# A change to a kernel

A Trainium2 kernel in raw Bass. Each change is traced through the code before it is run; then its result is given, and at the end why.

## The inputs

From the reference program:

~~~python
kernel_name = 'mk_gnn_resnorm_d4_gnn_r8_07f14a'
~~~

The reference program's inputs, by name, type and shape:

~~~text
x: float32 [12500, 64]
src: int32 [200000]
dst: int32 [200000]
edge_weight: float32 [200000]
edge_weight1: float32 [200000, 1]
L0_gnn_W1: float32 [64, 128]
L0_gnn_b1: float32 [128]
L0_gnn_W2: float32 [128, 64]
L0_gnn_b2: float32 [64]
L0_gnn_W3: float32 [64, 128]
L0_gnn_b3: float32 [128]
L0_gnn_W4: float32 [128, 64]
L0_gnn_b4: float32 [64]
L1_gnn_W1: float32 [128, 128]
L1_gnn_b1: float32 [128]
L1_gnn_Wt: float32 [1, 128]
L1_gnn_bt: float32 [128]
L1_gnn_W2: float32 [128, 128]
L1_gnn_b2: float32 [128]
L2_gnn_W1: float32 [64, 64]
L2_gnn_b1: float32 [64]
L2_gnn_W2: float32 [64, 64]
L2_gnn_b2: float32 [64]
L2_gnn_Wl: float32 [64, 64]
L2_gnn_bl: float32 [64]
L3_gnn_W1: float32 [3, 64, 64]
L3_gnn_b1: float32 [3, 64]
L3_gnn_gamma: float32 [3, 64]
L3_gnn_beta: float32 [3, 64]
L3_gnn_W2: float32 [3, 64, 64]
L3_gnn_b2: float32 [3, 64]
~~~

## The kernel

This version passes the check below. Parts that the changes do not touch are left out, as marked.

~~~python
from contextlib import ExitStack
import concourse.bass as bass
from concourse import mybir
ALU = mybir.AluOpType
ACT = mybir.ActivationFunctionType
AX = mybir.AxisListType
F32 = mybir.dt.float32
BF16 = mybir.dt.bfloat16
I32 = mybir.dt.int32
U32 = mybir.dt.uint32
P = 128
N = 12500
E = 200000
F = 64
H = 128
J = -(-N // P)
NPAD = J * P
U = 14
S = 4
T = -(-E // (P * S * U)) * S * U
G = T // U
EPAD = T * P
PAD_NODE = NPAD - 1
C = 7
NC = J // C
U1 = 8
K1 = 4
G1 = T // U1
TURNS = G // S
PARTS = [7, 4, 2, 1]
PART_OF = [q for q, n in enumerate(PARTS) for _ in range(n)]
TURNS1 = G1 // 2
CTURNS = NC // 2
CW = C * P // 2
KIND = ["wide", "narrow", "wide_skip", "residual", "conv", "conv_out", "gin", "gin", "gin"]
PHASES = len(KIND)
LN_AFTER = {3: 1, 5: 3, 8: 4}
ZERO_ROW = EPAD
ZERO_PHASES = (1, 2)
ZW = T * H // (G * len(ZERO_PHASES))
BN_PARTS = 25
BN_LEN = N // BN_PARTS
LN_EPS = 1e-5
BN_EPS = 1e-5
assert U % 2 == 0
assert sum(PARTS) == U
assert BN_PARTS * BN_LEN == N and BN_LEN <= 512
assert NC * C == J and NC % 2 == 0 and G % S == 0 and S % 2 == 0 and G1 % 2 == 0 and G1 * U1 == T and PAD_NODE >= N
assert U1 % K1 == 0 and G == NC * 2 * S and K1 == S
assert ZW * G * len(ZERO_PHASES) == T * H and ZW <= C * H
class Tally:
    def __init__(self, sem):
        self.sem, self.base, self.n = sem, 0, 0
    def up(self, ins, by=1):
        ins.then_inc(self.sem, by)
        self.n += by
        return ins
    def value(self):
        return self.base + self.n
    def enter(self, i, per_turn):
        self.start, self.per_turn = self.base + self.n, per_turn
        self.base, self.n = self.start + i * per_turn, 0
    def leave(self, turns):
        assert self.n == self.per_turn, (self.n, self.per_turn)
        self.base, self.n = self.start + turns * self.per_turn, 0
def gnn_program(nc, x_nodes, src_cols, dst_cols, weight_cols, time_cols, src_row, first_row, before, weights, out):
    with ExitStack() as ctx:
        def sb(name, shape, dt=F32):
            return ctx.enter_context(nc.sbuf_tensor(name, shape, dt))[:]
        def psum(name, shape):
            return ctx.enter_context(nc.psum_tensor(name, shape, F32))[:]
        def sem(name):
            return ctx.enter_context(nc.semaphore(name))
        table = nc.dram_tensor("table", (NPAD, F), F32).ap()
        partial = nc.dram_tensor("partial", (EPAD + P, F), F32).ap()
        table_v = table.rearrange("(p j) f -> p (j f)", p=P)
        partial_v = partial[0:EPAD, :].rearrange("(p t) f -> p (t f)", p=P)
        table_s = nc.dram_tensor("table_s", (NPAD, H), F32).ap()
        table_t = nc.dram_tensor("table_t", (NPAD, H), F32).ap()
        fill_t = nc.dram_tensor("fill_t", (EPAD, H), F32).ap()
        fill_v = fill_t.rearrange("(p t) f -> p (t f)", p=P)
        partial1 = nc.dram_tensor("partial1", (EPAD + P, H), F32).ap()
        partial1_v = partial1[0:EPAD, :].rearrange("(p t) f -> p (t f)", p=P)
        by_src = [nc.dram_tensor("by_src%d" % u, (NPAD, H), F32).ap() for u in range(K1)]
        by_src_v = [a.rearrange("(p j) f -> p (j f)", p=P) for a in by_src]
        in_order = {"src_cols": nc.dram_tensor("sorted_src_cols", (P, T), I32).ap(),
                    "src_row": nc.dram_tensor("sorted_src_row", (T, P), I32).ap(),
                    "time_cols": nc.dram_tensor("sorted_time_cols", (P, T), F32).ap()}
        dst_line = nc.dram_tensor("sorted_dst", (P, T), I32).ap()
        moved = [nc.dram_tensor("moved%d" % d, (EPAD, 4), F32).ap() for d in range(2)]
# ... lines 91 to 94 left out
        own = sb("own", [P, J * F])
        big = sb("big", [P, NPAD])
        edge_w = sb("edge_w", [P, T])
        src_idx_pad = sb("src_idx", [P, T + S * U], U32)
        src_idx = src_idx_pad[:, 0:T]
        mask_pad = sb("mask", [P, T + S * U])
        mask = mask_pad[:, 0:T]
        mask_g = sb("mask_g", [P, S, U])
        mask1_g = sb("mask1_g", [P, 2, U1])
        t_last = sb("t_last", [P, H])
        rows = sb("rows", [P, S, U * F])
        idx = sb("idx", [P, S, U], U32)
        node_idx = sb("node_idx", [P, J + 2 * C], U32)
        node_pos = sb("node_pos", [P, J], U32)
        nidx = sb("nidx", [P, 2, C], U32)
        agg = sb("agg", [P, 2, C * F])
        z = sb("z", [P, 2, C * F])
        tmp = sb("tmp", [P, C * F])
        zT = sb("zT", [F, C * P])
        hT = sb("hT", [P, C * P])
        bent = [hT[0:F, :], zT[:]]
# ... lines 116 to 150 left out
        HOT = U * P
# ... lines 152 to 179 left out
        W = {}
# ... lines 181 to 191 left out
        deg_ready = sem("deg_ready")
        cum_ready = sem("cum_ready")
        root_ready = sem("root_ready")
        root_in = sem("root_in")
        own_ready = sem("own_ready")
        table_out = sem("table_out")
        idx_ready = sem("idx_ready")
        pool_go = sem("pool_go")
        rows_in = [[sem("rows_in%d_%d" % (s, q)) for q in range(len(PARTS))] for s in range(S)]
        summed = sem("summed")
        stored = [sem("stored%d" % s) for s in range(S)]
        carry_turned = sem("carry_turned")
        carry_in = sem("carry_in")
        carry_added = sem("carry_added")
        nidx_ready = sem("nidx_ready")
        agg_in = [sem("agg_in0"), sem("agg_in1")]
        z_ready = sem("z_ready")
        z_turned = sem("z_turned")
        zT_ready = sem("zT_ready")
# ... lines 211 to 246 left out
        MATS = {0: (W["W1"][0], W["b1"][0], W["W2"][0]), 2: (W["W3"][0], W["b3"][0], W["W4"][0])}
# ... lines 248 to 251 left out
        TURNED = sorted(MATS)
        AHEAD = {"wide": 2, "wide_skip": 1, "conv": 2, "conv_out": 2}
        AHEAD_TWO = [k for k in TURNED if AHEAD.get(KIND[k]) == 2]
        HT_EXTRA = {k: NC * max(0, k - 6) for k in TURNED}
        LOADS = [(x_cur[:], x_nodes), (dst_i, dst_cols), (src_i, src_cols), (edge_w, weight_cols), (before_c, before),
                 (first_b, first_row.partition_broadcast(P))]
        for name, (t, ap, kind) in W.items():
            LOADS.append((t[:], ap.partition_broadcast(P) if kind == "row" else ap))
        def if_unsorted(eng):
            eng.wait_ge(flag_ready, 1)
            return eng.If(eng.value_load(sort_flag[0:1, 0:1], min_val=0, max_val=1) > 0)
        @block.sync
        def _(sp):
            for dst, source in LOADS:
                sp.dma_start(dst, source).then_inc(inputs_in, 16)
            for name, source in (("src_cols", src_cols), ("src_row", src_row), ("time_cols", time_cols)):
                sp.dma_start(in_order[name], source).then_inc(copies_in, 16)
            with if_unsorted(sp):
                sp.dma_start(time_i, time_cols).then_inc(cols_in, 16)
                for d in range(2):
                    sp.wait_ge(edge_moved, 16 * T * (d + 1))
                    by_edge = "(t p) q -> p t q" if d == 0 else "(p t) q -> p t q"
                    sp.dma_start(edges, moved[d].rearrange(by_edge, p=P)).then_inc(edges_in, 16)
                sp.wait_ge(unpacked, 1)
# ... lines 276 to 280 left out
                    sp.dma_start(dst_line, dst_i).then_inc(lines_out, 16)
                    sp.wait_ge(lines_out, 64)
                    sp.dma_start(before_c[1:P, :], dst_line[0:P - 1, T - 1:T]).then_inc(again_in, 16)
                    sp.dma_start(first_b, dst_line[:, 0].partition_broadcast(P)).then_inc(again_in, 16)
            sp.wait_ge(zero_made, 1)
            sp.dma_start(partial[EPAD:EPAD + P, :], zeros[:, 0:F]).then_inc(zero_in, 16)
            sp.dma_start(partial1[EPAD:EPAD + P, :], zeros[:, 0:H]).then_inc(zero_in, 16)
            for s in range(S):
                sp.sem_inc(stored[s], 16)
            def store_table(k):
                with sp.Fori(0, NC) as c:
                    sp.wait_ge(own_ready, c + NC * k + 1)
                    sp.dma_start(table_v[:, bass.ds(c * (C * F), C * F)], own[:, bass.ds(c * (C * F), C * F)]).then_inc(table_out, 16)
            def layer1():
                for h in range(2):
                    sp.sem_inc(s_out[h], 16)
                with sp.Fori(0, CTURNS) as i:
                    for h in range(2):
                        c = i * 2 + h
                        at = bass.ds(c * (C * H), C * H)
                        sp.wait_ge(new_s_ready, c + 1)
                        sp.dma_start(table_s.rearrange("(p j) f -> p (j f)", p=P)[:, at], new_s[:, h]).then_inc(s_out[h], 16)
                        sp.wait_ge(new_t_ready, c + 1)
                        sp.dma_start(table_t.rearrange("(p j) f -> p (j f)", p=P)[:, at], new_t[:, h]).then_inc(t_saved[h], 16)
                for h in range(2):
                    sp.wait_ge(s_out[h], 16 * CTURNS + 16)
                    sp.wait_ge(t_saved[h], 16 * CTURNS)
                    sp.wait_ge(t_out[h], 16 * C * CTURNS)
                sp.wait_ge(copies_in, 48)
                for h in range(2):
                    sp.sem_inc(stored1[h], 16)
                def load_group(m, h):
                    at = bass.ds(m * U1, U1)
                    sp.wait_ge(edge_free1, m + 1)
                    sp.dma_start(time_c[:, h, :], in_order["time_cols"][:, at]).then_inc(edge_in[h], 16)
                    sp.dma_start(src_c[:, h, :], in_order["src_cols"][:, at]).then_inc(edge_in[h], 16)
                    sp.dma_start(src_b[:, h, :], in_order["src_row"].rearrange("t p -> (t p)")[bass.ds(m * (U1 * P), U1 * P)]
                                 .partition_broadcast(P)).then_inc(edge_in[h], 16)
                    sp.dma_start(rows_t[:, h], fill_v[:, bass.ds(m * W1G, W1G)]).then_inc(edge_in[h], 16)
                def store_group(m, h):
                    sp.wait_ge(summed1, m + 1)
                    sp.dma_start(partial1_v[:, bass.ds(m * W1G, W1G)], sums1[:, h]).then_inc(stored1[h], 16)
                for h in range(2):
                    load_group(h, h)
                with sp.Fori(0, TURNS1 - 1) as i:
                    for h in range(2):
                        load_group(i * 2 + (h + 2), h)
                        store_group(i * 2 + h, h)
                for h in range(2):
                    store_group(2 * (TURNS1 - 1) + h, h)
                for h in range(2):
                    sp.wait_ge(stored1[h], TURNS1 * 16 + 16)
                for u in range(K1):
                    sp.wait_ge(added[u], 16 * U1 // K1 * G1)
                with sp.Fori(0, CTURNS) as i:
                    for h in range(2):
                        c = i * 2 + h
                        sp.wait_ge(parts_free, c + 1)
                        for u in range(K1):
                            sp.dma_start(both_parts[:, h, u, :], by_src_v[u][:, bass.ds(c * (C * H), C * H)]).then_inc(parts_in[h], 16)
            for k in range(PHASES):
                if k == 4:
                    layer1()
                store_table(k)
                each = 2 * S
                with sp.Fori(0, G // each) as i:
                    for q in range(each):
                        n = i * each + q
                        s = q % S
                        sp.wait_ge(summed, n + (G * k + S + 1))
                        sp.dma_start(partial_v[:, bass.ds(n * (U * F), U * F)], rows[:, s]).then_inc(stored[s], 16)
                        if k in ZERO_PHASES:
                            sp.dma_start(fill_v[:, bass.ds((n + ZERO_PHASES.index(k) * G) * ZW, ZW)],
                                         zeros[:, 0:ZW]).then_inc(fill_zeroed, 16)
                        if k == 3 and q % 2:
                            sp.dma_start(by_src_v[q // 2][:, bass.ds(i * (C * H), C * H)], zeros[:, 0:C * H]).then_inc(zeroed, 16)
            with sp.Fori(0, NC) as c:
                at = bass.ds(c * (C * F), C * F)
                sp.wait_ge(result_ready, c + 1)
                sp.dma_start(out[:, at], x_cur[:, at]).then_inc(result_out, 16)
            sp.wait_ge(result_out, 16 * NC)
            sp.wait_ge(inputs_in, 16 * len(LOADS))
            sp.wait_ge(copies_in, 48)
            sp.wait_ge(zero_in, 32)
            sp.wait_ge(zeroed, 16 * NC * K1)
            sp.wait_ge(fill_zeroed, 16 * G * len(ZERO_PHASES))
            sp.wait_ge(table_out, 16 * NC * PHASES)
            for s in range(S):
                sp.wait_ge(stored[s], 16 * TURNS * PHASES + 16)
        @block.gpsimd
        def _(pool):
# ... lines 372 to 377 left out
                        pool.wait_ge(rank_ready, t + (T * d + 1))
                        pool.sem_inc(pool_go, 1)
                        pool.indirect_dma_start(
                            out=moved[d], out_offset=bass.IndirectOffsetOnAxis(ap=move_idx, axis=0),
                            in_=moving, in_offset=None).then_inc(edge_moved, 16)
                        pool.wait_ge(edge_moved, t * 16 + (16 * T * d + 16))
                        pool.sem_inc(edge_free, 1)
            def gather_edges(k):
                pool.wait_ge(table_out, 16 * NC * (k + 1))
                with pool.Fori(0, TURNS) as i:
                    for s in range(S):
                        n = (i + TURNS * k) * S + s
                        pool.wait_ge(idx_ready, n + 1)
                        pool.wait_ge(stored[s], (i + TURNS * k) * 16 + 16)
                        pool.wait_ge(summed, n + 2)
                        pool.sem_inc(pool_go, 1)
                        for u in range(U):
                            pool.indirect_dma_start(
                                out=rows[:, s, u * F:(u + 1) * F], out_offset=None, in_=table,
                                in_offset=bass.IndirectOffsetOnAxis(ap=idx[:, s, u:u + 1], axis=0),
                            ).then_inc(rows_in[s][PART_OF[u]], 16)
            def add_carries(k):
                for s in range(S):
                    pool.wait_ge(stored[s], 16 * TURNS * (k + 1) + 16)
                pool.wait_ge(zero_in, 32)
                pool.wait_ge(carry_in, k + 1)
                pool.indirect_dma_start(
                    out=partial, out_offset=bass.IndirectOffsetOnAxis(ap=carry_idx, axis=0),
                    in_=carry_rows[:, 0:F], in_offset=None, compute_op=ALU.add,
                ).then_inc(carry_added, 16)
                pool.wait_ge(carry_added, 16 * (k + 1))
            def gather_nodes(k):
                with pool.Fori(0, CTURNS) as i:
                    for h in range(2):
                        pool.wait_ge(nidx_ready, (i + (CTURNS + 1) * k) * 2 + h + 1)
                        pool.sem_inc(pool_go, 1)
                        for c in range(C):
                            pool.indirect_dma_start(
                                out=agg[:, h, c * F:(c + 1) * F], out_offset=None, in_=partial,
                                in_offset=bass.IndirectOffsetOnAxis(ap=nidx[:, h, c:c + 1], axis=0),
                            ).then_inc(agg_in[h], 16)
            def layer1():
                def gather(m, h):
                    pool.wait_ge(idx1_ready, m + 1)
                    pool.sem_inc(pool_go, 1)
                    for u in range(U1):
                        pool.indirect_dma_start(
                            out=rows_s[:, h, u * H:(u + 1) * H], out_offset=None, in_=table_s,
                            in_offset=bass.IndirectOffsetOnAxis(ap=idx1[:, h, u:u + 1], axis=0),
                        ).then_inc(rows1_in[h], 16)
# ... lines 428 to 444 left out
                def place_targets(m, h):
                    pool.wait_ge(pos_ready, m + 1)
                    pool.wait_ge(new_t_ready, m + 1)
                    pool.sem_inc(pool_go, 1)
                    for c in range(C):
                        pool.indirect_dma_start(
                            out=fill_t, out_offset=bass.IndirectOffsetOnAxis(ap=nidx[:, h, c:c + 1], axis=0),
                            in_=new_t[:, h, c * H:(c + 1) * H], in_offset=None,
                            bounds_check=EPAD - 1, oob_is_err=False,
                        ).then_inc(t_out[h], 16)
                pool.wait_ge(fill_zeroed, 16 * G * len(ZERO_PHASES))
                pool.wait_ge(zeroed, 16 * NC * K1)
                pool.sem_inc(t_free, 2)
# ... lines 458 to 510 left out
        def _(pe):
# ... lines 512 to 531 left out
            def clear(counts):
                pe.matmul(counts, zero_lo, zero_hi, start=True, stop=False, skip_group_check=True)
            def close(counts):
                return pe.matmul(counts, zero_lo, zero_hi, start=False, stop=True, skip_group_check=True)
            def count(counts, h):
                for u in range(U):
                    ins = pe.matmul(counts, hot_lo[:, h, u // 2, :, u % 2], hot_hi[:, h, u // 2, :, u % 2], start=False, stop=False, skip_group_check=True)
                return ins
# ... lines 540 to 552 left out
            def count_sources():
                clear(src_counts)
                pe.sem_inc(count_used, 2)
                with pe.Fori(0, G // 2) as i:
                    for h in range(2):
                        pe.wait_ge(count_ready, i * 2 + h + 1)
                        pe.sem_inc(pe_go, 1)
                        count(src_counts, h).then_inc(count_used, 1)
                close(src_counts).then_inc(src_counted, 1)
            def chain_carries(k):
                pe.wait_ge(summed, G * (k + 1) + S)
                pe.matmul(ps_last[:, 0, 0:F], chain, rows[:, S - 1, (U - 1) * F:U * F], start=True, stop=True).then_inc(carry_turned, 1)
            def transform_nodes(k):
                first, _, second = MATS[k]
                wide = first.shape[1]
                gin = KIND[k] == "gin"
                done = NC * TURNED.index(k)
                def turn(c, h):
                    pe.wait_ge(z_ready, c + (done + 1))
                    pe.sem_inc(pe_go, 1)
                    for b in range(C):
                        ins = pe.transpose(ps_main[0:F, b // 4, (b % 4) * P:(b % 4 + 1) * P],
                                           z[:, h, b * F:(b + 1) * F], ident[:])
                    ins.then_inc(z_turned, 1)
                def widen(c):
                    pe.wait_ge(zT_ready, c + (done + 1))
                    pe.sem_inc(pe_go, 1)
                    for b in range(2):
                        ins = pe.matmul(ps_main[0:wide, 2 + b, 0:CW], first, zT[:, b * CW:(b + 1) * CW],
                                        start=True, stop=True)
                    ins.then_inc(h_done, 1)
                def project(c, h):
                    if KIND[k] == "wide_skip":
                        pe.wait_ge(skip_ready, c + 1)
                    else:
                        pe.wait_ge(hT_ready, c + (done + HT_EXTRA[k] + 1))
                    pe.sem_inc(pe_go, 1)
                    for b in range(C):
                        ins = pe.matmul(ps_out[:, h, b * F:(b + 1) * F], hT[0:wide, b * P:(b + 1) * P], second,
                                        start=True, stop=True)
                    ins.then_inc(o_done, 1)
# ... lines 594 to 654 left out
                def merge_hidden(m, h):
                    pe.wait_ge(hid_ready, m + 1)
                    pe.wait_ge(same_ready, m + 1)
                    pe.sem_inc(pe_go, 1)
                    for u in range(U1):
                        ins = pe.matmul(ps_main[:, 2 * h + u // 4, (u % 4) * H:(u % 4 + 1) * H], same[:, h, u],
                                        hid[:, h, u * H:(u + 1) * H], start=True, stop=True)
                    ins.then_inc(group1_done, 1)
# ... lines 663 to 697 left out
                    transform_nodes(k)
                if k == 3:
                    layer1()
        @block.scalar
        def _(act):
            with if_unsorted(act):
                act.sem_inc(act_go, 1)
            act.wait_ge(root_ready, 1)
            nc.scalar.activation(dinv[:], small[:, 0], ACT.Sqrt).then_inc(root_in, 1)
            def take_carries(k):
                act.wait_ge(carry_turned, k + 1)
                nc.scalar.copy(carry_rows[:, 0:F], ps_last[:, 0, 0:F]).then_inc(carry_in, 1)
            def bend_nodes(k):
                first, bias, _ = MATS[k]
                wide = first.shape[1]
                kind = KIND[k]
                bend = ACT.Identity if kind in ("conv_out", "gin") else ACT.Relu
                done = NC * TURNED.index(k)
                def take_turned(c):
                    act.wait_ge(z_turned, c + (done + 1))
                    act.sem_inc(act_go, 1)
                    nc.scalar.copy(zT[:, 0:512], ps_main[0:F, 0])
                    nc.scalar.copy(zT[:, 512:C * P], ps_main[0:F, 1, 0:C * P - 512]).then_inc(zT_ready, 1)
                def bend_block(c):
                    act.wait_ge(h_done, c + (done + 1))
                    act.sem_inc(act_go, 1)
                    if kind != "gin":
                        for b in range(2):
                            ins = nc.scalar.activation(hT[0:wide, b * CW:(b + 1) * CW],
                                                       ps_main[0:wide, 2 + b, 0:CW], bend, bias=bias)
                    if kind in ("gin", "wide"):
                        for b in range(2):
                            ins = nc.scalar.activation(big[0:wide, bass.ds(c * (C * P) + b * CW, CW)],
                                                       ps_main[0:wide, 2 + b, 0:CW], bend, bias=bias)
                    ins.then_inc(hT_ready, 1)
                if kind == "gin":
                    with act.Fori(0, NC) as c:
                        take_turned(c)
                        bend_block(c)
                else:
                    take_turned(0)
                    with act.Fori(0, NC - 1) as c:
                        bend_block(c)
                        take_turned(c + 1)
                    bend_block(NC - 1)
                if kind == "gin":
                    act.wait_ge(bn_var, k - 5)
                    nc.scalar.activation(bn[:, 3:4], bn[:, 2:3], ACT.Sqrt).then_inc(bn_root, 1)
                    act.wait_ge(bn_ready, k - 5)
                    with act.Fori(0, CTURNS) as i:
                        for h in range(2):
                            c = i * 2 + h
                            act.wait_ge(o_done, c + (NC * TURNED.index(k) - 1))
                            act.sem_inc(act_go, 1)
                            nc.scalar.activation(bent[h], big[0:F, bass.ds(c * (C * P), C * P)], ACT.Relu,
                                                 bias=bn[:, 5:6], scale=bn[:, 4:5]).then_inc(hT_ready, 1)
            def root(n):
                act.wait_ge(ln_var, n)
                nc.scalar.activation(small[:, 3], small[:, 2], ACT.Sqrt).then_inc(ln_root, 1)
            def layer1():
                def turn_features(m):
                    act.wait_ge(x_turned, m + 1)
                    act.sem_inc(act_go, 1)
                    nc.scalar.copy(zT[:, 0:512], ps_out[0:F, 0])
                    nc.scalar.copy(zT[:, 512:C * P], ps_out[0:F, 1, 0:C * P - 512]).then_inc(xT_ready, 1)
                def take_targets(m, h):
                    act.wait_ge(st_done, m + 1)
                    act.wait_ge(t_free, m + 1)
                    act.sem_inc(act_go, 1)
                    nc.scalar.copy(new_t[:, h, 0:512], ps_main[:, 2])
                    nc.scalar.copy(new_t[:, h, 512:C * H], ps_main[:, 3, 0:C * H - 512]).then_inc(new_t_ready, 1)
                with act.Fori(0, CTURNS) as i:
                    for h in range(2):
                        turn_features(i * 2 + h)
                        take_targets(i * 2 + h, h)
                def bend_hidden(m, h):
                    act.wait_ge(time_ready, m + 1)
                    act.sem_inc(act_go, 1)
                    nc.scalar.activation(t_emb, t_emb, ACT.Silu).then_inc(t_ready, 1)
                    act.wait_ge(arg_ready, m + 1)
                    act.wait_ge(group1_done, m + 1)
                    act.sem_inc(act_go, 1)
                    nc.scalar.activation(hid[:, h], arg, ACT.Silu).then_inc(hid_ready, 1)
                def take_merged(m, h):
                    act.wait_ge(group1_done, m + 3)
                    act.wait_ge(added_free, m + 1)
                    act.sem_inc(act_go, 1)
                    nc.scalar.copy(merged[:, h, 0:512], ps_main[:, 2 * h])
                    nc.scalar.copy(merged[:, h, 512:1024], ps_main[:, 2 * h + 1]).then_inc(merged_out, 1)
                last = G1 - 1
                bend_hidden(0, 0)
                with act.Fori(0, TURNS1 - 1) as i:
                    for h in range(2):
                        bend_hidden(i * 2 + (h + 1), 1 - h)
                        take_merged(i * 2 + h, h)
                bend_hidden(last, 1)
                take_merged(last - 1, 0)
                take_merged(last, 1)
                act.wait_ge(carry1_turned, 1)
                nc.scalar.copy(carry_rows, ps_last[:, 0, 0:H]).then_inc(carry1_in, 1)
                for u in range(K1):
                    act.wait_ge(added[u], 16 * U1 // K1 * G1)
                act.sem_inc(parts_free, 2)
                with act.Fori(0, NC) as c:
                    act.wait_ge(sd_turned, c + 2)
                    for b, (start, end) in enumerate(((0, 512), (512, C * P))):
                        nc.scalar.copy(hT[:, start:end], ps_main[:, b, 0:end - start])
                        ins = nc.scalar.copy(dT[:, start:end], ps_main[:, 2 + b, 0:end - start])
                    ins.then_inc(sd_ready, 1)
            for k in range(PHASES):
                take_carries(k)
                if k in MATS:
                    bend_nodes(k)
                if k in LN_AFTER:
                    root(LN_AFTER[k])
                if k == 3:
                    layer1()
                    root(2)
        @block.vector
        def _(v):
            tt, ts = nc.vector.tensor_tensor, nc.vector.tensor_scalar
            step = v_step
            def settle():
                v.wait_ge(step.sem, step.value())
            def per_node(t, j0, n=C):
                return t[:, bass.ds(j0, n)].unsqueeze(2).to_broadcast([P, n, F])
            def split(t):
                return t.rearrange("p (j f) -> p j f", f=F)
            def sort_edges():
                def then(ins):
                    s_step.up(ins)
                    v.wait_ge(s_step.sem, s_step.value())
                def tile_hot(t):
                    v.wait_ge(digit_used, s_used[0])
                    v.sem_inc(v_go, 1)
                    then(nc.vector.tensor_copy(digit_col, digit[:, bass.ds(t, 1)]))
                    ts(digit_hot, iota_f, digit_col, None, ALU.is_equal).then_inc(digit_ready, 1)
                v.wait_ge(cols_in, 16)
                for q, source in enumerate((src_i, dst_i, edge_w, time_i)):
                    then(nc.vector.tensor_copy(edges[:, :, q], source))
                for d in range(2):
# ... lines 839 to 888 left out
            step.up(ts(upper[:], iota_f[:], part_f[:], None, ALU.is_gt))
            v.wait_ge(inputs_in, 16 * len(LOADS))
            step.up(tt(col_f[:, 1:T], dst_i[:, 1:T], dst_i[:, 0:T - 1], ALU.is_lt))
            step.up(tt(col_f[:, 0:1], dst_i[:, 0:1], before_c, ALU.is_lt))
# ... lines 893 to 898 left out
            def parts(source, lo, hi):
                step.up(ts(col_i, source, P - 1, None, ALU.bitwise_and))
                settle()
                step.up(nc.vector.tensor_copy(lo, col_i))
                settle()
                step.up(ts(col_i, source, 7, None, ALU.logical_shift_right))
                settle()
                step.up(nc.vector.tensor_copy(hi, col_i))
                settle()
            parts(dst_i, dst_lo, dst_hi)
            v.sem_inc(keys_ready, 1)
            def hot(target, key, at, width):
                shape = [P, target.shape[1], width, 2]
                return tt(target, iota_pair[:, 0:width].unsqueeze(1).to_broadcast(shape),
                          key[:, at].rearrange("p (v w) -> p v w", w=2).unsqueeze(2).to_broadcast(shape), ALU.is_equal)
# ... lines 914 to 935 left out
            for s in range(S):
                step.up(nc.vector.tensor_copy(mask_g[:, s], mask[:, s * U:(s + 1) * U]))
                nc.vector.tensor_copy(idx[:, s], src_idx[:, s * U:(s + 1) * U]).then_inc(idx_ready, 1)
            v.sem_inc(summed, S)
            v.wait_ge(counted, 1)
# ... lines 941 to 970 left out
            def make_table(kind, chunk, c):
                if kind == "scaled":
                    tt(split(own[:, chunk]), split(x_cur[:, chunk]), per_node(dinv, c * C), ALU.mult).then_inc(own_ready, 1)
                else:
                    nc.vector.tensor_copy(own[:, chunk], x_cur[:, chunk]).then_inc(own_ready, 1)
            CENTER_STEPS = 5
            def center(c):
                def on():
                    settle()
                    v.sem_inc(v_go, 1)
# ... lines 981 to 983 left out
                on()
                step.up(ts(small[:, 1][:, nodes], small[:, 0][:, nodes], 1.0 / F, None, ALU.mult))
                on()
                step.up(tt(split(own[:, at]), split(x_cur[:, at]), per_node(small[:, 1], c * C), ALU.subtract))
                on()
                step.up(tt(tmp[:], own[:, at], own[:, at], ALU.mult))
                on()
                step.up(nc.vector.tensor_reduce(small[:, 0][:, nodes], split(tmp[:]), AX.X, ALU.add))
            def add_runs(k, weighted):
                if k > 0:
                    v.wait_ge(carry_turned, k)
                step.up(nc.vector.memset(rows[:, S - 1, (U - 1) * F:U * F], 0.0))
                settle()
                with v.Fori(0, TURNS) as i:
                    step.enter(i, S * (U + 1 + weighted * len(PARTS)))
                    for s in range(S):
                        n = (i + TURNS * k) * S + s
                        if k == 0:
                            v.wait_ge(count_used, n + 1)
                            v.sem_inc(v_go, 1)
                        for u in range(U):
                            q = PART_OF[u]
                            if u == 0 or PART_OF[u - 1] != q:
                                n_in = PARTS[q]
                                v.wait_ge(rows_in[s][q], (i + TURNS * k) * (16 * n_in) + 16 * n_in)
                                v.sem_inc(v_go, 1)
                                if weighted:
                                    fresh = rows[:, s, u * F:(u + n_in) * F].rearrange("p (u f) -> p u f", f=F)
                                    weight = edge_w[:, bass.ds((i * S + s) * U + u, n_in)].unsqueeze(2).to_broadcast([P, n_in, F])
                                    step.up(tt(fresh, fresh, weight, ALU.mult))
                            before = rows[:, s, (u - 1) * F:u * F] if u else rows[:, (s - 1) % S, (U - 1) * F:U * F]
                            settle()
                            v.sem_inc(v_go, 1)
                            step.up(nc.vector.scalar_tensor_tensor(
                                rows[:, s, u * F:(u + 1) * F], before, mask_g[:, s, u:u + 1],
                                rows[:, s, u * F:(u + 1) * F], ALU.mult, ALU.add))
                            if k == 0:
                                pair, at = slice(u // 2, u // 2 + 1), bass.ds(n * U + u // 2 * 2, 2)
                                if u % 2 == 0:
                                    hot(hot_lo[:, s % 2, pair], src_lo, at, P)
                                else:
                                    ins = hot(hot_hi[:, s % 2, pair], src_hi, at, J)
                                    if u == U - 1:
                                        ins.then_inc(count_ready, 1)
                        settle()
                        v.sem_inc(summed, 1)
                        ahead = bass.ds((i * S + (s + S)) * U, U)
                        nc.vector.tensor_copy(idx[:, s], src_idx_pad[:, ahead]).then_inc(idx_ready, 1)
                        step.up(nc.vector.tensor_copy(mask_g[:, s], mask_pad[:, ahead]))
                    step.leave(TURNS)
                settle()
            def finish_nodes(k):
                kind = KIND[k]
                per = {"wide": 1, "wide_skip": 1, "narrow": 3, "residual": 5 + CENTER_STEPS, "conv": 1, "conv_out": 3 + CENTER_STEPS, "gin": 0}[kind]
                for h in range(2):
                    nc.vector.tensor_copy(nidx[:, h], node_idx[:, h * C:(h + 1) * C]).then_inc(nidx_ready, 1)
                done = NC * TURNED.index(k) if k in MATS else 0
                def take_sums(c, h, turn, free=False, first=False):
                    chunk = bass.ds(c * (C * F), C * F)
                    v.wait_ge(agg_in[h], (turn + CTURNS * k) * (16 * C) + 16 * C)
                    v.sem_inc(v_go, 1)
                    if not free:
                        v.wait_ge(z_turned, c + (done - 1))
                        v.sem_inc(v_go, 1)
                    if kind == "gin":
                        tt(z[:, h], agg[:, h], own[:, chunk], ALU.add).then_inc(z_ready, 1)
                    else:
                        if kind in AHEAD:
                            settle()
# ... lines 1053 to 1057 left out
                        v.sem_inc(v_go, 1)
                        ins = tt(split(z[:, h]), split(tmp[:]), per_node(dinv, c * C), ALU.mult)
                        if k in MATS:
                            ins.then_inc(z_ready, 1)
                        else:
                            step.up(ins)
                    nc.vector.tensor_copy(nidx[:, h], node_idx[:, bass.ds(c * C + 2 * C, C)]).then_inc(nidx_ready, 1)
                def finish(c, h, last_taken=None):
                    chunk = bass.ds(c * (C * F), C * F)
                    if kind in ("narrow", "residual"):
# ... lines 1068 to 1073 left out
                        if kind == "narrow":
                            nc.vector.scalar_tensor_tensor(split(own[:, chunk]), split(tmp[:]), 0.0,
                                                           per_node(dinv, c * C), ALU.max, ALU.mult).then_inc(own_ready, 1)
                        else:
                            step.up(nc.vector.scalar_tensor_tensor(z[:, h], tmp[:], 0.0, x_cur[:, chunk],
# ... lines 1079 to 1100 left out
                    else:
                        tt(split(own[:, chunk]), split(product), per_node(dinv, c * C), ALU.mult).then_inc(own_ready, 1)
                if kind in AHEAD:
                    ahead = AHEAD[kind]
# ... lines 1105 to 1134 left out
            def norm_hidden(k):
# ... lines 1136 to 1153 left out
                with v.Fori(0, CTURNS) as i:
                    step.enter(i, 2 * (1 + CENTER_STEPS) if last else 0)
                    for h in range(2):
# ... lines 1157 to 1164 left out
                        tt(split(z[:, h]), split(ps_out[:, h, 0:C * F]), W["gb2"][0][:, l * F:(l + 1) * F].unsqueeze(1)
                           .to_broadcast([P, C, F]), ALU.add).then_inc(o_taken, 1)
                        v.wait_ge(o_taken, c + (NC * l + 3))
                        v.sem_inc(v_go, 1)
# ... lines 1169 to 1174 left out
                    step.leave(CTURNS)
            def norm_layer(table, last=False):
                settle()
                ts(small[:, 2], small[:, 0], 1.0 / F, LN_EPS, ALU.mult, ALU.add).then_inc(ln_var, 1)
                norm_layer.n += 1
                v.wait_ge(ln_root, norm_layer.n)
# ... lines 1181 to 1197 left out
            def layer1():
                def spread(t, n=C):
                    return t.unsqueeze(1).to_broadcast([P, n, t.shape[1]])
                def settled():
                    settle()
                    v.sem_inc(v_go, 1)
                for h in range(2):
                    nc.vector.tensor_copy(z[:, h], x_cur[:, h * (C * F):(h + 1) * (C * F)]).then_inc(x_ready, 1)
                def take_sources(c, h, turn, more):
                    v.wait_ge(t_free, c + 1)
                    v.sem_inc(v_go, 1)
                    nc.vector.tensor_copy(nidx[:, h], node_pos[:, bass.ds(c * C, C)]).then_inc(pos_ready, 1)
                    v.wait_ge(st_done, c + 1)
                    v.wait_ge(s_out[h], turn * 16 + 16)
                    v.sem_inc(v_go, 1)
                    for b, n in ((0, 4), (1, C - 4)):
# ... lines 1214 to 1235 left out
                def place_group(m, h):
                    nc.vector.tensor_copy(idx1[:, h], src_idx_pad[:, bass.ds(m * U1, U1)]).then_inc(idx1_ready, 1)
                    v.sem_inc(edge_free1, 1)
                def by_tile(t):
                    return t.rearrange("p (u c) -> p u c", u=U1)
# ... lines 1241 to 1249 left out
                with v.Fori(0, TURNS1) as i:
                    step.enter(i, 2 * (5 + 2 * U1))
                    for h in range(2):
                        m = i * 2 + h
                        def chain_tiles(target, fresh, last):
                            for u in range(U1):
                                before = target[:, h, (u - 1) * H:u * H] if u else last
                                settled()
                                step.up(nc.vector.scalar_tensor_tensor(
                                    target[:, h, u * H:(u + 1) * H], before, mask1_g[:, h, u:u + 1],
                                    fresh[:, h, u * H:(u + 1) * H], ALU.mult, ALU.add))
# ... lines 1261 to 1302 left out
                        nc.vector.scalar_tensor_tensor(add_idx[:, h], earlier[:, h], float(2 * NPAD),
                                                       src_idx[:, bass.ds(m * U1, U1)], ALU.mult, ALU.add).then_inc(add_idx_ready, 1)
                        v.wait_ge(hid_ready, m + 1)
                        v.wait_ge(stored1[h], i * 16 + 16)
# ... lines 1307 to 1312 left out
                for h in range(2):
                    nc.vector.tensor_copy(nidx[:, h], node_idx[:, h * C:(h + 1) * C]).then_inc(nidx1_ready, 1)
                def sum_parts(c, h, turn, begun=True):
                    v.wait_ge(parts_in[h], turn * (16 * K1) + 16 * K1)
                    if begun:
                        v.wait_ge(sd_turned, c)
                    v.sem_inc(v_go, 1)
                    step.up(tt(part_sums[:, h], both_parts[:, h, 0:2], both_parts[:, h, 2:4], ALU.add))
                    settled()
                    v.sem_inc(parts_free, 1)
                    tt(part_sums[:, h, 0], part_sums[:, h, 0], part_sums[:, h, 1], ALU.add).then_inc(parts_summed, 1)
                def add_updates(c, h):
                    chunk = bass.ds(c * (C * F), C * F)
                    v.wait_ge(sd_turned, c + 2)
                    v.sem_inc(v_go, 1)
                    nc.vector.tensor_copy(nidx[:, h], node_idx[:, bass.ds(c * C + 2 * C, C)]).then_inc(nidx1_ready, 1)
                    v.wait_ge(o1_done, c + 1)
                    settled()
                    tt(x_cur[:, chunk], ps_out[:, h, 0:C * F], x_cur[:, chunk], ALU.add).then_inc(o1_taken, 1)
                    v.wait_ge(o1_taken, c + 3)
                    center(c)
# ... lines 1334 to 1363 left out
BY_HIDDEN = ("L3_gnn_b1", "L3_gnn_gamma", "L3_gnn_beta")
def kernel(x, src, dst, edge_weight, edge_weight1, **w):
# ... lines 1366 to 1368 left out
    def padded(a, n, value):
        a = np.asarray(a).reshape(len(a), -1)
        return np.concatenate([a, np.full((n - len(a), a.shape[1]), value, a.dtype)])
# ... lines 1372 to 1390 left out
    ap = {n: nc.dram_tensor("in_" + n, a.shape, mybir.dt.from_np(a.dtype), kind="ExternalInput").ap() for n, a in arrays.items()}
    def mat(name):
        return (ap[name], list(ap[name].shape), "mat")
    def row(name):
        return (ap[name], [P, ap[name].shape[0]], "row")
    def col(name):
        return (ap[name].rearrange("(p o) -> p o", o=1), [ap[name].shape[0], 1], "col")
# ... lines 1398 to 1404 left out
    def layers_in(name):
        return (ap[name].rearrange("l k m -> k l m"), [F, 3, F], "mat")
    def layer_cols(name):
        return (ap[name], [F, 3], "mat")
# ... lines 1409 to 1411 left out
    out = nc.dram_tensor("out_0_dram", (P, J * F), F32, kind="ExternalOutput").ap()
# ... lines 1413 to 1418 left out
~~~

## The check

Each version is built for the chip and then run in the instruction-level simulator with its race detector on. The run must end, and the outputs must be finite and agree with the reference within bounds. A version can fail by a data race, a semaphore race, a deadlock, NaN or inf, wrong values, a read of memory that it has not written, or a refusal by the build. The simulator fills memory that was never written with NaN and refuses most reads of bytes that still belong to an earlier tile.

## Change 1, to the kernel above

~~~diff
--- before.py
+++ after.py
@@ -29,6 +29,10 @@
 TURNS = G // S
 PARTS = [7, 4, 2, 1]
 PART_OF = [q for q, n in enumerate(PARTS) for _ in range(n)]
+PAIRS = TURNS // 2
+FETCH_SEMS = 8
+PER_SEM = P // FETCH_SEMS
+SP_ROWS = [11, 11, 11, 11, 11, 9, 0, 0]
 TURNS1 = G1 // 2
 CTURNS = NC // 2
 CW = C * P // 2
@@ -43,7 +47,7 @@
 LN_EPS = 1e-5
 BN_EPS = 1e-5
 assert U % 2 == 0
-assert sum(PARTS) == U
+assert sum(PARTS) == U and PARTS[-1] == 1 and TURNS % 2 == 0 and sum(SP_ROWS) == P // 2 and len(SP_ROWS) == 2 * S
 assert BN_PARTS * BN_LEN == N and BN_LEN <= 512
 assert NC * C == J and NC % 2 == 0 and G % S == 0 and S % 2 == 0 and G1 % 2 == 0 and G1 * U1 == T and PAD_NODE >= N
 assert U1 % K1 == 0 and G == NC * 2 * S and K1 == S
@@ -103,6 +107,7 @@
         mask1_g = sb("mask1_g", [P, 2, U1])
         t_last = sb("t_last", [P, H])
         rows = sb("rows", [P, S, U * F])
+        fetched = sb("fetched", [P, PAIRS * F])
         idx = sb("idx", [P, S, U], U32)
         node_idx = sb("node_idx", [P, J + 2 * C], U32)
         node_pos = sb("node_pos", [P, J], U32)
@@ -198,6 +203,7 @@
         idx_ready = sem("idx_ready")
         pool_go = sem("pool_go")
         rows_in = [[sem("rows_in%d_%d" % (s, q)) for q in range(len(PARTS))] for s in range(S)]
+        fetch_in = [sem("fetch_in%d" % q) for q in range(FETCH_SEMS)]
         summed = sem("summed")
         stored = [sem("stored%d" % s) for s in range(S)]
         carry_turned = sem("carry_turned")
@@ -260,6 +266,12 @@
         def if_unsorted(eng):
             eng.wait_ge(flag_ready, 1)
             return eng.If(eng.value_load(sort_flag[0:1, 0:1], min_val=0, max_val=1) > 0)
+        def fetch_row(eng, k, i, p):
+            if p % PER_SEM == 0:
+                eng.wait_ge(fetch_in[p // PER_SEM], (i + PAIRS * k) * (16 * PER_SEM) + 16)
+            column = (i * (2 * S) + (2 * S - 1)) * U + (U - 1)
+            row = eng.value_load(src_idx_pad[p:p + 1, bass.ds(column, 1)], min_val=0, max_val=NPAD - 1)
+            eng.dma_start(fetched[p:p + 1, bass.ds(i * F, F)], table[bass.ds(row, 1), :]).then_inc(fetch_in[p // PER_SEM], 16)
         @block.sync
         def _(sp):
             for dst, source in LOADS:
@@ -287,6 +299,8 @@
             sp.dma_start(partial1[EPAD:EPAD + P, :], zeros[:, 0:H]).then_inc(zero_in, 16)
             for s in range(S):
                 sp.sem_inc(stored[s], 16)
+            for part in fetch_in:
+                sp.sem_inc(part, 16)
             def store_table(k):
                 with sp.Fori(0, NC) as c:
                     sp.wait_ge(own_ready, c + NC * k + 1)
@@ -343,10 +357,14 @@
                     layer1()
                 store_table(k)
                 each = 2 * S
+                sp.wait_ge(table_out, 16 * NC * (k + 1))
+                sp.wait_ge(idx_ready, S)
                 with sp.Fori(0, G // each) as i:
                     for q in range(each):
                         n = i * each + q
                         s = q % S
+                        for p in range(sum(SP_ROWS[:q]), sum(SP_ROWS[:q + 1])):
+                            fetch_row(sp, k, i, p)
                         sp.wait_ge(summed, n + (G * k + S + 1))
                         sp.dma_start(partial_v[:, bass.ds(n * (U * F), U * F)], rows[:, s]).then_inc(stored[s], 16)
                         if k in ZERO_PHASES:
@@ -384,14 +402,15 @@
                         pool.sem_inc(edge_free, 1)
             def gather_edges(k):
                 pool.wait_ge(table_out, 16 * NC * (k + 1))
-                with pool.Fori(0, TURNS) as i:
-                    for s in range(S):
-                        n = (i + TURNS * k) * S + s
+                with pool.Fori(0, PAIRS) as i:
+                    for q in range(2 * S):
+                        s, turn = q % S, i * 2 + (q // S + TURNS * k)
+                        n = i * (2 * S) + (q + TURNS * S * k)
                         pool.wait_ge(idx_ready, n + 1)
-                        pool.wait_ge(stored[s], (i + TURNS * k) * 16 + 16)
+                        pool.wait_ge(stored[s], turn * 16 + 16)
                         pool.wait_ge(summed, n + 2)
                         pool.sem_inc(pool_go, 1)
-                        for u in range(U):
+                        for u in range(U - 1 if q == 2 * S - 1 else U):
                             pool.indirect_dma_start(
                                 out=rows[:, s, u * F:(u + 1) * F], out_offset=None, in_=table,
                                 in_offset=bass.IndirectOffsetOnAxis(ap=idx[:, s, u:u + 1], axis=0),
@@ -704,6 +723,12 @@
                 act.sem_inc(act_go, 1)
             act.wait_ge(root_ready, 1)
             nc.scalar.activation(dinv[:], small[:, 0], ACT.Sqrt).then_inc(root_in, 1)
+            def fetch_rows(k):
+                act.wait_ge(table_out, 16 * NC * (k + 1))
+                act.wait_ge(idx_ready, S)
+                with act.Fori(0, PAIRS) as i:
+                    for p in range(P // 2, P):
+                        fetch_row(act, k, i, p)
             def take_carries(k):
                 act.wait_ge(carry_turned, k + 1)
                 nc.scalar.copy(carry_rows[:, 0:F], ps_last[:, 0, 0:F]).then_inc(carry_in, 1)
@@ -805,6 +830,7 @@
                         ins = nc.scalar.copy(dT[:, start:end], ps_main[:, 2 + b, 0:end - start])
                     ins.then_inc(sd_ready, 1)
             for k in range(PHASES):
+                fetch_rows(k)
                 take_carries(k)
                 if k in MATS:
                     bend_nodes(k)
@@ -994,10 +1020,12 @@
                     v.wait_ge(carry_turned, k)
                 step.up(nc.vector.memset(rows[:, S - 1, (U - 1) * F:U * F], 0.0))
                 settle()
-                with v.Fori(0, TURNS) as i:
-                    step.enter(i, S * (U + 1 + weighted * len(PARTS)))
-                    for s in range(S):
-                        n = (i + TURNS * k) * S + s
+                with v.Fori(0, PAIRS) as i:
+                    step.enter(i, 2 * S * (U + 1 + weighted * len(PARTS)))
+                    for slot in range(2 * S):
+                        s, turn = slot % S, i * 2 + (slot // S + TURNS * k)
+                        here = i * (2 * S) + slot
+                        n = here + TURNS * S * k
                         if k == 0:
                             v.wait_ge(count_used, n + 1)
                             v.sem_inc(v_go, 1)
@@ -1005,18 +1033,27 @@
                             q = PART_OF[u]
                             if u == 0 or PART_OF[u - 1] != q:
                                 n_in = PARTS[q]
-                                v.wait_ge(rows_in[s][q], (i + TURNS * k) * (16 * n_in) + 16 * n_in)
+                                by_row = slot == 2 * S - 1 and q == len(PARTS) - 1
+                                if by_row:
+                                    for part in range(FETCH_SEMS):
+                                        v.wait_ge(fetch_in[part], (i + PAIRS * k) * (16 * PER_SEM) + (16 * PER_SEM + 16))
+                                elif s == S - 1 and q == len(PARTS) - 1:
+                                    v.wait_ge(rows_in[s][q], (i + PAIRS * k) * 16 + 16)
+                                else:
+                                    v.wait_ge(rows_in[s][q], turn * (16 * n_in) + 16 * n_in)
                                 v.sem_inc(v_go, 1)
                                 if weighted:
-                                    fresh = rows[:, s, u * F:(u + n_in) * F].rearrange("p (u f) -> p u f", f=F)
-                                    weight = edge_w[:, bass.ds((i * S + s) * U + u, n_in)].unsqueeze(2).to_broadcast([P, n_in, F])
+                                    fresh = fetched[:, bass.ds(i * F, F)] if by_row else rows[:, s, u * F:(u + n_in) * F]
+                                    fresh = fresh.rearrange("p (u f) -> p u f", f=F)
+                                    weight = edge_w[:, bass.ds(here * U + u, n_in)].unsqueeze(2).to_broadcast([P, n_in, F])
                                     step.up(tt(fresh, fresh, weight, ALU.mult))
                             before = rows[:, s, (u - 1) * F:u * F] if u else rows[:, (s - 1) % S, (U - 1) * F:U * F]
                             settle()
                             v.sem_inc(v_go, 1)
+                            taken = fetched[:, bass.ds(i * F, F)] if by_row else rows[:, s, u * F:(u + 1) * F]
                             step.up(nc.vector.scalar_tensor_tensor(
                                 rows[:, s, u * F:(u + 1) * F], before, mask_g[:, s, u:u + 1],
-                                rows[:, s, u * F:(u + 1) * F], ALU.mult, ALU.add))
+                                taken, ALU.mult, ALU.add))
                             if k == 0:
                                 pair, at = slice(u // 2, u // 2 + 1), bass.ds(n * U + u // 2 * 2, 2)
                                 if u % 2 == 0:
@@ -1027,10 +1064,10 @@
                                         ins.then_inc(count_ready, 1)
                         settle()
                         v.sem_inc(summed, 1)
-                        ahead = bass.ds((i * S + (s + S)) * U, U)
+                        ahead = bass.ds((i * (2 * S) + (slot + S)) * U, U)
                         nc.vector.tensor_copy(idx[:, s], src_idx_pad[:, ahead]).then_inc(idx_ready, 1)
                         step.up(nc.vector.tensor_copy(mask_g[:, s], mask_pad[:, ahead]))
-                    step.leave(TURNS)
+                    step.leave(PAIRS)
                 settle()
             def finish_nodes(k):
                 kind = KIND[k]
~~~

### Trace

1. Hunks in order.
- Constants: PAIRS, FETCH_SEMS, PER_SEM, SP_ROWS, and one longer assert.
- New SBUF buffer `fetched` [P, PAIRS*F], fp32.
- Eight semaphores `fetch_in`.
- `fetch_row`: a register load from `src_idx_pad`, then a one-row DMA from `table` to `fetched`.
- SP: adds 16 to each `fetch_in`, waits on `table_out` and `idx_ready`, and issues rows 0..63 between its stores.
- Pool: `gather_edges` runs over pairs of turns; slot 7 loses its tile u=13.
- Activation engine: `fetch_rows(k)` comes before `take_carries(k)`, for rows 64..127.
- Vector: `add_runs` runs over pairs, with new waits and operands for slot 7, new `ahead` and new `step` counts.

2. Numbers. P*S*U = 7168, and 200000/7168 rounds up to 28, so T = 1568, G = 112, TURNS = 28, PAIRS = 14. J = 98, NC = 14, NPAD = 12544. SP_ROWS sums to 55 + 9 = 64 over 8 entries, which meets the assert. PER_SEM = 16. `fetched` takes 14*64*4 = 3584 bytes per partition. Several allocations are left out, so the total cannot be formed; the growth is small against the 208 KiB that the Trainium skill, page SBUF, gives as usable.

3. Which column is fetched? `column = (i * (2 * S) + (2 * S - 1)) * U + (U - 1)`. Trip 0: 7*14+13 = 111. Trip 6: 55*14+13 = 783. Trip 13: 111*14+13 = 1567 = T-1. The old gather of n = 7 used `idx[:, 3, 13:14]`, copied from columns 98..111, so its last column is 111 too. Both name the same edge. The largest legal node is PAD_NODE = 12543, equal to `max_val`.

4. Is `src_idx_pad` written before SP or the activation engine loads it? Both wait `idx_ready, S`. Those four increments come from `tensor_copy(idx[:, s], src_idx[:, ...])`, which itself reads `src_idx`. The writer stands in left-out lines, so whether the same instruction fills column 1567 is not visible. The Vector copies stand after that preparation in the printed order. No printed line writes `src_idx` later, in layer 1 either.

5. Could a fetch read an old `table`? SP passes `sp.wait_ge(table_out, 16 * NC * (k + 1))` after `store_table(k)`, and the activation engine waits for the same value. For k=0 that is 224, the full increments of all 14 stores, so every chunk has landed. In the other direction, the stores of table k+1 wait on `own_ready`, and Vector gives it only after `add_runs(k)`, where it waited for every fetch of phase k. The waits on `table_out` and `fetch_in` together close both directions.

6. `fetch_in` values. SP starts each at 16. At trip 0, k=0, the issuing wait is 16, and Vector waits for 16*16+16 = 272. At trip 1 the issuing wait is 272 and Vector waits for 528. At trip 13, Vector waits for 13*256+272 = 3600. For k=1, trip 0 the issuing wait is 14*256+16 = 3600, which joins up. The last value is 9*14*256+16 = 32272. Can a partial count of two trips meet a wait? The next trip cannot issue on that semaphore until all 16 rows of the earlier one are counted, so 272 means 16 complete DMAs. The skill page on DMA warns of two in-flight DMAs filling one count; here no wait uses an intermediate count. Rows 0..63 belong to semaphores 0..3 on SP and 64..127 to 4..7 on the activation engine, so no semaphore takes fetch DMAs from two engines.

7. Is `fetched` overwritten while in use? Within a phase each trip has its own 64 columns, so the activation engine may run ahead through all 14 trips. In phase k+1 trip 0 writes columns 0..63 again. Its issuer has waited for table k+1, which follows Vector's reads and its in-place weight multiply in phase k through `settle()` and `own_ready`. Ordered.

8. Slot 7 on Vector. For u=0..12 the parts 7, 4 and 2 wait on `rows_in[3][q]` with `turn*(16*n_in)+16*n_in`. Pool issues those 13 tiles for turn 1, so part 0 reaches 112 at slot 3 and 224 at slot 7. Part 3 of s=3 is gathered only at slot 3: the wait is `(i + PAIRS*k)*16 + 16`, giving 16, 32 and so on, one per pair. For s=0..2 part 3 still counts each turn. `by_row` is set anew at u=0, 7, 11 and 13, so `taken` is `fetched` only at slot 7, u=13.

9. Vector now writes `rows[:, 3, 13*F:14*F]` at slot 7 with no gather before it. Could the store of slot 3 still read those bytes? Pool waits `stored[3]` at turn*16+16 before issuing slot 7's other 13 tiles, for i=0 a value of 32, which includes the store of slot 3. Vector then waits for those tiles, so the store is finished. Slot 4's read of that tile as `before` is earlier on Vector and passes many `settle()` calls. The write is safe.

10. Pool's reuse condition `summed >= n+2`: with `summed` starting at 4, n=3 needs one finished slot, so the phase's memset of the last tile precedes the gather into it. n = i*8+q+112k runs 0..111 in phase 0 and starts at 112 in phase 1, the old numbers.

11. `step` counts. Per slot there are U steps, one mask copy and four weight multiplies if weighted; eight slots make `2 * S * (U + 1 + weighted * len(PARTS))`: 120, or 152 weighted. The fetched multiply is still one step, followed by `settle()` before its result is read. `ahead` ends at (104+7+4)*14+14 = 1624 = T+S*U, the end of the padded array.

12. Cycles? SP issues 11 rows, then waits for the sum of slot 0; its last nine rows go out at q=5, before the wait for slot 5. Vector needs them at slot 7. Slot 7's gather needs slot 3's store, issued at q=3. SP's fetch waits need only DMA completions. The activation engine blocks in `fetch_rows(k)` only on table k, and what earlier phases ask of it stands before that in its program; `root_in` precedes phase 0, and `layer1(); root(2)` precede phase 4. No loop of waits forms.

13. Legality. DMAs from SP and the activation engine go DRAM to SBUF without a cast, fp32 to fp32. The single-input pieces `fetched` and `rows` start on partition 0 for Vector. Register loads from SBUF already serve `if_unsorted`, but there with a static address; here the address depends on `i`, the dtype is U32, and SP holds 64 loads per loop body. The Trainium skill does not say how many such registers the builder allows, so a refusal remains possible but is not shown.

14. Weighing. No printed line leaves an access unordered, a count unmet or a value changed. The riskiest new access is the fetched rows read by Vector at slot 7; the eight waits on `fetch_in` at the full trip count close it. Remaining doubt sits in register use and space. The forecast is that the change passes.

Verdict before the run: it passes the check (chance of passing: 77 in 100).

### Result

The version passed the check. It also gave the right result on a Trainium2 chip.

## Why change 1 passed

A near version failed with a semaphore race:

~~~text
SemaphoreRace: DVE (I-40016) waits for semaphore $140 fetch_in4 >= 256, which can be met by Activation (I-22489) (incremented it to 16), Activation (I-22515) (incremented it to 32), Activation (I-22541) (incremented it to 48), Activation (I-22567) (incremented it to 64), Activation (I-22593) (incremented it to 80), Activation (I-22619) (incremented it to 96), Activation (I-22645) (incremented it to 112), Activation (I-22671) (incremented it to 128), Activation (I-22697) (incremented it to 144), Activation (I-22723) (incremented it to 160), Activation (I-22749) (incremented it to 176), Activation (I-22775) (incremented it to 192), Activation (I-22801) (incremented it to 208), Activation (I-22 [cut]
~~~

From that version to this one:

~~~diff
--- before.py
+++ after.py
@@ -267,5 +267,7 @@
             eng.wait_ge(flag_ready, 1)
             return eng.If(eng.value_load(sort_flag[0:1, 0:1], min_val=0, max_val=1) > 0)
-        def fetch_row(eng, i, p):
+        def fetch_row(eng, k, i, p):
+            if p % PER_SEM == 0:
+                eng.wait_ge(fetch_in[p // PER_SEM], (i + PAIRS * k) * (16 * PER_SEM) + 16)
             column = (i * (2 * S) + (2 * S - 1)) * U + (U - 1)
             row = eng.value_load(src_idx_pad[p:p + 1, bass.ds(column, 1)], min_val=0, max_val=NPAD - 1)
@@ -298,4 +300,6 @@
             for s in range(S):
                 sp.sem_inc(stored[s], 16)
+            for part in fetch_in:
+                sp.sem_inc(part, 16)
             def store_table(k):
                 with sp.Fori(0, NC) as c:
@@ -361,5 +365,5 @@
                         s = q % S
                         for p in range(sum(SP_ROWS[:q]), sum(SP_ROWS[:q + 1])):
-                            fetch_row(sp, i, p)
+                            fetch_row(sp, k, i, p)
                         sp.wait_ge(summed, n + (G * k + S + 1))
                         sp.dma_start(partial_v[:, bass.ds(n * (U * F), U * F)], rows[:, s]).then_inc(stored[s], 16)
@@ -725,5 +729,5 @@
                 with act.Fori(0, PAIRS) as i:
                     for p in range(P // 2, P):
-                        fetch_row(act, i, p)
+                        fetch_row(act, k, i, p)
             def take_carries(k):
                 act.wait_ge(carry_turned, k + 1)
@@ -1033,5 +1037,5 @@
                                 if by_row:
                                     for part in range(FETCH_SEMS):
-                                        v.wait_ge(fetch_in[part], (i + PAIRS * k) * (16 * PER_SEM) + 16 * PER_SEM)
+                                        v.wait_ge(fetch_in[part], (i + PAIRS * k) * (16 * PER_SEM) + (16 * PER_SEM + 16))
                                 elif s == S - 1 and q == len(PARTS) - 1:
                                     v.wait_ge(rows_in[s][q], (i + PAIRS * k) * 16 + 16)
~~~

The easiest place to break was the shared count on `fetch_in`. Sixteen one-row DMAs per pair share one semaphore, and each adds 16. `fetch_rows(k)` has no wait on Vector between trips, so the activation engine can run on.

In the near version `fetch_row(eng, i, p)` had no wait and the semaphores started at 0. Vector's wait was `fetch_in4 >= 256`, the sum of 16 rows of trip 0. The message lists Activation's increments by 16 that can meet it. It is cut before the last ones; the extra are likely rows of trip 1, which can fill the count while a row of trip 0 is in flight.

This version keeps it right with `eng.wait_ge(fetch_in[p // PER_SEM], (i + PAIRS * k) * (16 * PER_SEM) + 16)` at the first row of each group. SP's initial 16 makes the first wait 16, and Vector's wait becomes 272. Trip 1 cannot issue on a semaphore below 272, so only the initial 16 and all 16 rows of trip 0 meet it.

The deciding rule is in the message, a wait that different increments can meet. The DMA page states the hazard too: two DMAs in flight on one semaphore can fill a count early. The near version on the chip: not run.

The trace in hindsight. The forecast was right. Step 6 decided it: issuing wait 272, Vector's wait 272, last value 32272, all recounted correct.

Step 12 is false in "blocks in `fetch_rows(k)` only on table k": it also waits `idx_ready, S` and, per group, `fetch_in`, whose first 16 comes from SP. These are still met. Step 13 is false in "single-input pieces": `scalar_tensor_tensor` takes `before` and `taken`, and `tt(fresh, fresh, weight, ALU.mult)` two tensors; all start at partition 0.

Steps 5 and 7 rest partly on left-out lines for where `own_ready` rises after `add_runs(k)`; step 4 on the unseen writer of `src_idx_pad`. The pass settles, for the simulator, the open doubts about space, registers and that writer; the chip run was right too.

To carry over. When many DMAs of a loop share one semaphore, a wait takes the count of a single trip and the issuer can run ahead, check that the issuer waits for the whole earlier trip's count before it issues the next on that semaphore.
